# Starting the edge placement before the grid clear ends: separate buffers for the first two source rows, and a later clear wait on the Vector engine

A Trainium2 kernel in raw Bass, reviewed for correctness before it was run.

## The reference

~~~python
import numpy as np
import jax
import jax.numpy as jnp
def _softmax(x, axis=-1):
    return jax.nn.softmax(x, axis=axis)
def _gelu(x):
    return jax.nn.gelu(x, approximate=True)
def _silu(x):
    return jax.nn.silu(x)
def _sigmoid(x):
    return jax.nn.sigmoid(x)
def _layernorm(x, axis=-1, eps=1e-05):
    m = jnp.mean(x, axis=axis, keepdims=True)
    v = jnp.var(x, axis=axis, keepdims=True)
    return (x - m) / jnp.sqrt(v + eps)
def _scatter_add(tgt, idx, src, axis=0):
    return tgt.at[idx].add(src)
def _segment_sum(src, seg, n):
    return jax.ops.segment_sum(src, seg, n)
kernel_name = 'mk_gnn_preln_d2_gnn_r8_5d20ee'
def setup_inputs(seed: int=0):
    np.random.seed(seed)
    _w = jnp.asarray
    def _rec_inputs():
        import jax
        import jax.numpy as jnp
        _gk = jax.random.key(seed)
        x = -0.0007083 + 1.001 * jax.random.normal(jax.random.fold_in(_gk, 1), (6250, 48), jnp.float32)
        src = jax.random.randint(jax.random.fold_in(_gk, 2), (200000,), 0, 6250, jnp.int32)
        dst = jax.random.randint(jax.random.fold_in(_gk, 3), (200000,), 0, 6250, jnp.int32)
        _o = jnp.argsort(dst, stable=True)
        src = src[_o]
        dst = dst[_o]
        edge_attr_40 = jax.random.uniform(jax.random.fold_in(_gk, 12), (200000, 40), jnp.float32, 0.0, 1)
        edge_weight = jax.random.uniform(jax.random.fold_in(_gk, 14), (200000,), jnp.float32, 0.0, 7.99999)
        node_type_119 = jax.random.randint(jax.random.fold_in(_gk, 15), (6250,), 0, 119, jnp.int32)
        node_vec = jax.random.uniform(jax.random.fold_in(_gk, 16), (6250,), jnp.float32, 0.0, 3.99996)
        return (x, src, dst, edge_attr_40, edge_weight, node_type_119, node_vec)
    x, src, dst, edge_attr_40, edge_weight, node_type_119, node_vec = _rec_inputs()
    def _L0_gnn_setup():
        import jax, jax.numpy as jnp
        import numpy as np
        N = 6250
        E = 150000
        H = 48
        RBF = 40
        L = 4
        NELEM = 119
        G = 32
        CUT = 6.0
        def _ln(x, g, b):
            m = x.mean(-1, keepdims=True)
            v = ((x - m) ** 2).mean(-1, keepdims=True)
            return (x - m) * jax.lax.rsqrt(v + 1e-05) * g + b
        key = jax.random.key(seed)
        k = jax.random.split(key, 16)
        s = 0.1
        return {'h': jax.random.normal(k[0], (N, H), jnp.float32), 'edge_index': jax.random.randint(k[1], (2, E), 0, N), 'edge_attr': jax.random.uniform(k[2], (E, RBF), dtype=jnp.float32), 'distances': jax.random.uniform(k[3], (E,), dtype=jnp.float32) * 8.0, 'atom_z': jax.random.randint(k[4], (N,), 0, NELEM), 'node_mult': jax.random.uniform(k[5], (N,), dtype=jnp.float32) * 3.0 + 1.0, 'batch': jnp.sort(jax.random.randint(k[6], (N,), 0, 64)), 'Wq': jax.random.normal(k[7], (L, H, H), jnp.float32) * s, 'gq': jnp.ones((L, H), jnp.float32), 'bq': jnp.zeros((L, H), jnp.float32), 'Wk': jax.random.normal(k[8], (L, H, H), jnp.float32) * s, 'gk': jnp.ones((L, H), jnp.float32), 'bk': jnp.zeros((L, H), jnp.float32), 'Wm': jax.random.normal(k[9], (L, H, H), jnp.float32) * s, 'Wu': jax.random.normal(k[10], (L, 2 * H, H), jnp.float32) * s, 'go': jnp.ones((L, H), jnp.float32), 'bo': jnp.zeros((L, H), jnp.float32), 'F1W': jax.random.normal(k[11], (RBF, H), jnp.float32) * s, 'F1b': jnp.zeros((H,), jnp.float32), 'F2W': jax.random.normal(k[12], (H, H), jnp.float32) * s, 'F2b': jnp.zeros((H,), jnp.float32), 'gn': jnp.ones((H,), jnp.float32), 'bn': jnp.zeros((H,), jnp.float32), 'emb': jax.random.normal(k[13], (NELEM, G), jnp.float32) * 0.01, 'adapt': jax.random.normal(k[14], (G, G), jnp.float32) * 0.01}
    _L0_gnn_all = _L0_gnn_setup()
    _L0_gnn_in = {k: v for k, v in _L0_gnn_all.items() if k in ('Wq', 'gq', 'bq', 'Wk', 'gk', 'bk', 'Wm', 'Wu', 'go', 'bo', 'F1W', 'F1b', 'F2W', 'F2b', 'gn', 'bn', 'emb', 'adapt')}
    del _L0_gnn_all
    def _L1_gnn_setup():
        import jax, jax.numpy as jnp
        import numpy as np
        N = 12500
        E = 200000
        D = 48
        K = 5
        ALPHA = 0.8
        key = jax.random.key(seed)
        k1, k2 = jax.random.split(key)
        x = jax.random.normal(k1, (N, D), dtype=jnp.float32)
        edge_index = jax.random.randint(k2, (2, E), 0, N, dtype=jnp.int32)
        return {'x': x, 'edge_index': edge_index}
    _L1_gnn_all = _L1_gnn_setup()
    _L1_gnn_in = {k: v for k, v in _L1_gnn_all.items() if k in ()}
    del _L1_gnn_all
    return {'x': x, 'src': src, 'dst': dst, 'edge_attr_40': edge_attr_40, 'edge_weight': edge_weight, 'node_type_119': node_type_119, 'node_vec': node_vec, 'L0_gnn_Wq': _L0_gnn_in['Wq'], 'L0_gnn_gq': _L0_gnn_in['gq'], 'L0_gnn_bq': _L0_gnn_in['bq'], 'L0_gnn_Wk': _L0_gnn_in['Wk'], 'L0_gnn_gk': _L0_gnn_in['gk'], 'L0_gnn_bk': _L0_gnn_in['bk'], 'L0_gnn_Wm': _L0_gnn_in['Wm'], 'L0_gnn_Wu': _L0_gnn_in['Wu'], 'L0_gnn_go': _L0_gnn_in['go'], 'L0_gnn_bo': _L0_gnn_in['bo'], 'L0_gnn_F1W': _L0_gnn_in['F1W'], 'L0_gnn_F1b': _L0_gnn_in['F1b'], 'L0_gnn_F2W': _L0_gnn_in['F2W'], 'L0_gnn_F2b': _L0_gnn_in['F2b'], 'L0_gnn_gn': _L0_gnn_in['gn'], 'L0_gnn_bn': _L0_gnn_in['bn'], 'L0_gnn_emb': _L0_gnn_in['emb'], 'L0_gnn_adapt': _L0_gnn_in['adapt']}
def reference(x, src, dst, edge_attr_40, edge_weight, node_type_119, node_vec, L0_gnn_Wq, L0_gnn_gq, L0_gnn_bq, L0_gnn_Wk, L0_gnn_gk, L0_gnn_bk, L0_gnn_Wm, L0_gnn_Wu, L0_gnn_go, L0_gnn_bo, L0_gnn_F1W, L0_gnn_F1b, L0_gnn_F2W, L0_gnn_F2b, L0_gnn_gn, L0_gnn_bn, L0_gnn_emb, L0_gnn_adapt):
    import jax
    import jax.numpy as jnp
    def _L0_gnn_ref(h, edge_index, edge_attr, distances, atom_z, node_mult, batch, Wq, gq, bq, Wk, gk, bk, Wm, Wu, go, bo, F1W, F1b, F2W, F2b, gn, bn, emb, adapt):
        import jax, jax.numpy as jnp
        import numpy as np
        N = 6250
        E = 150000
        H = 48
        RBF = 40
        L = 4
        NELEM = 119
        G = 32
        CUT = 6.0
        def _ln(x, g, b):
            m = x.mean(-1, keepdims=True)
            v = ((x - m) ** 2).mean(-1, keepdims=True)
            return (x - m) * jax.lax.rsqrt(v + 1e-05) * g + b
        src, dst = (edge_index[0], edge_index[1])
        gate = jax.nn.silu(edge_attr @ F1W + F1b) @ F2W + F2b
        ei = emb[atom_z[src]]
        ej = emb[atom_z[dst]]
        gate = gate + (ei * (ej @ adapt)).sum(-1, keepdims=True)
        cw = jnp.where(distances < CUT, 0.5 * (jnp.cos(jnp.pi * distances / CUT) + 1.0), 0.0)
        mj = node_mult[dst]
        msg = gate * h[dst] * (cw * mj)[:, None]
        agg = jax.ops.segment_sum(msg, src, num_segments=N)
        tot = jnp.clip(jax.ops.segment_sum(mj, src, num_segments=N), 1e-08, None)
        h = _ln(h + agg / tot[:, None], gn, bn)
        logm = jnp.log(jnp.clip(node_mult, 1.0, None))
        for i in range(L):
            Q = _ln(h @ Wq[i], gq[i], bq[i])
            K = _ln(h @ Wk[i], gk[i], bk[i])
            qi = Q[src]
            kj = K[dst]
            score = (qi * kj).sum(-1) + 0.1 * (edge_attr * qi[:, :RBF]).sum(-1) + logm[dst]
            smax = jax.ops.segment_max(score, src, num_segments=N)
            es = jnp.exp(jnp.minimum(score - smax[src], 20.0))
            denom = jax.ops.segment_sum(es, src, num_segments=N)
            alpha = es / (denom[src] + 1e-10)
            m = h[dst] @ Wm[i]
            aggi = jax.ops.segment_sum(alpha[:, None] * m, src, num_segments=N)
            z = jnp.concatenate([h, aggi], axis=-1) @ Wu[i]
            z = jnp.where(z > 0, z, 0.01 * z)
            h = _ln(h + z, go[i], bo[i])
        return h
    def _L1_gnn_ref(x, edge_index):
        import jax, jax.numpy as jnp
        import numpy as np
        N = 12500
        E = 200000
        D = 48
        K = 5
        ALPHA = 0.8
        n = x.shape[0]
        loops = jnp.arange(n, dtype=edge_index.dtype)
        row = jnp.concatenate([edge_index[0], loops])
        col = jnp.concatenate([edge_index[1], loops])
        deg = jax.ops.segment_sum(jnp.ones(row.shape, x.dtype), col, num_segments=n)
        dinv = jnp.where(deg > 0, jax.lax.rsqrt(deg), jnp.zeros((), x.dtype))
        w = dinv[row] * dinv[col]
        def step(h, _):
            m = jax.ops.segment_sum(w[:, None] * h[row], col, num_segments=n)
            h = (1.0 - ALPHA) * m + ALPHA * x
            return (h, None)
        h, _ = jax.lax.scan(step, x, None, length=K)
        return h
    edge_index = jnp.stack([src, dst])
    batch0 = jnp.zeros((6250,), jnp.int32)
    h = jnp.maximum(_layernorm(x, axis=-1), 0.0)
    x = x + _L0_gnn_ref(h, edge_index, edge_attr_40, edge_weight, node_type_119, node_vec, batch0, L0_gnn_Wq, L0_gnn_gq, L0_gnn_bq, L0_gnn_Wk, L0_gnn_gk, L0_gnn_bk, L0_gnn_Wm, L0_gnn_Wu, L0_gnn_go, L0_gnn_bo, L0_gnn_F1W, L0_gnn_F1b, L0_gnn_F2W, L0_gnn_F2b, L0_gnn_gn, L0_gnn_bn, L0_gnn_emb, L0_gnn_adapt)
    h = jnp.maximum(_layernorm(x, axis=-1), 0.0)
    x = x + _L1_gnn_ref(h, edge_index)
    return x
_drawn_inputs = setup_inputs
def setup_inputs(seed=0):
    import zlib
    import numpy as np
    out = dict(_drawn_inputs(seed))
    spreads = {'L0_gnn_gq': (1.0, 0.2),
     'L0_gnn_bq': (0.0, 0.1),
     'L0_gnn_gk': (1.0, 0.2),
     'L0_gnn_bk': (0.0, 2.0),
     'L0_gnn_go': (1.0, 0.2),
     'L0_gnn_bo': (0.0, 0.1),
     'L0_gnn_F1b': (0.0, 0.716),
     'L0_gnn_F2b': (0.0, 0.1),
     'L0_gnn_gn': (1.0, 0.2),
     'L0_gnn_bn': (0.0, 0.1)}
    factors = {'L0_gnn_emb': 64.0, 'L0_gnn_adapt': 64.0}
    for name, (base, spread) in spreads.items():
        noise = np.random.default_rng([zlib.crc32(name.encode()), seed]).standard_normal(out[name].shape)
        drawn = base * np.exp(spread * noise) if base else spread * noise
        out[name] = jnp.asarray(drawn.astype(out[name].dtype))
    for name, factor in factors.items():
        out[name] = (out[name] * factor).astype(out[name].dtype)
    return out
~~~

## The kernel before

This version passed the check below.

Parts that the change does not touch are left out, as marked.

~~~python
from contextlib import ExitStack
import concourse.bass as bass
from concourse import mybir
F32, BF16, F16, FP8 = mybir.dt.float32, mybir.dt.bfloat16, mybir.dt.float16, mybir.dt.float8e4
I32, I16 = mybir.dt.int32, mybir.dt.int16
ALU, ACT, AX = mybir.AluOpType, mybir.ActivationFunctionType, mybir.AxisListType
ds = bass.ds
N, E, H, RBF, L, G, NELEM = 6250, 200000, 48, 40, 4, 32, 119
CUT, KSTEP, ALPHA = 6.0, 5, 0.8
P = 128
NB = -(-N // P)
TAIL = N - (NB - 1) * P
NPAD = NB * P
CAP = P
EP = 125
SPINS = 6
KEY_MID = 1568.0
KC = 2
FIRST_LAID, LAID_GAP = 36, 3
SR = 8
ET = E // EP
NS = 8
HG = 16
SC = ET // NS
JB = 8
CELLS = NB * NB
GRID = CELLS * P
NOV = E // P
NX = NOV + CELLS
SPILL = GRID + (NOV + 1) * P
SPARE, ZERO = NX, NOV
XW = 49
F_GATE = RBF
F_SRC, F_DST, F_CUT, F_BS, F_BD, RW = (RBF + H + i for i in range(6))
FW = H + 1 + 2 * G
LEAD, READY = 4, 8
GC = 7
NG = NB // GC
KW = H + 1
KS = 8
ONE8 = 0x38
DW = 2 * H + 1
GW = H + 1 + G
TW = KW + DW
BIG = 1e30
HALF_PI = 1.5707963267948966
ENGINES = ("sync", "tensor", "vector", "scalar", "gpsimd")
def build(nc, x, src, dst, edge_attr_40, edge_weight, node_type_119, node_vec, Wq, gq, bq, Wk, gk, bk, Wm, Wu, go,
          bo, F1W, F1b, F2W, F2b, gn, bn, emb, adapt, out):
    REC = nc.dram_tensor("edge_records", (SPILL + (P - EP) * SR * NS, RW), F32)
    KEYS = nc.dram_tensor("edge_keys", (SC, NS * EP), F16)
    SOURCES = nc.dram_tensor("edge_source_blocks", (2, SC, NS // 2 * EP), BF16)
    EXTRA = nc.dram_tensor("extra_records", ((NX + 1) * P, RW), F32)
    OHD = nc.dram_tensor("one_hots", (NB, 3, P, NG, GC * P // 4), F32)
    ATT = nc.dram_tensor("attributes", (NB, P, NG, GC * XW), F32)
    SLOT = nc.dram_tensor("slots_of_edges", (NB, P, 2 * NB * KS), BF16)
    LIST = nc.dram_tensor("extra_list", (P * 32, 5), I32)
    KINDS = nc.dram_tensor("kind_table", (NELEM, 2 * G), F32)
    ADJ = nc.dram_tensor("adjacency", (NG, P, NB, GC * P // 4), F32)
# ... lines 60 to 64 left out
    with ctx:
        def sem(name):
            return ctx.enter_context(nc.semaphore(name))
        order, turn, absorb = sem("order"), sem("turn"), sem("absorb")
        s_idx = sem("slots_done")
        s_gated = sem("first_records_gated")
        s_hot, s_bst = sem("first_place_hots"), sem("first_place_sources_marked")
        s_found, s_looked = sem("place_cells_counted_bases_found"), sem("place_bases_looked_up_and_step_before_done")
        s_kept, s_keys = sem("rows_in_dram"), [sem(f"key_rows_loaded_{k}") for k in range(2)]
        s_srcrows = [sem(f"source_rows_loaded_{k}") for k in range(2)]
        m_in, m_hid, m_act, m_out = (sem("mlp_" + n) for n in ("taken_sources_marked", "flipped_hidden", "activated_assembled", "multiplied"))
        s_scat = [sem(f"records_scattered_{k}") for k in range(4)]
        s_edges = [sem(f"edge_loads_{k}") for k in range(2)]
        s_flips, s_hdve = sem("kinds_keys_flipped_cells_counted"), sem("hist_dve")
        s_init, s_ends, s_clear = sem("weights_loaded"), sem("edge_ends_loaded"), sem("grid_cleared")
        s_aload = [sem(f"adj_loaded_{k}") for k in range(2)]
        s_apes, s_afold = sem("adj_multiplied"), sem("adj_folded")
# ... lines 82 to 153 left out
        def sb(stack, name, shape, dt=F32):
            return stack.enter_context(nc.sbuf_tensor(name, shape, dt))
        X = sb(ctx, "X", [P, NB, H])
        HA = sb(ctx, "HA", [P, NB, DW])
        HN, ACC = HA[:, :, 0:H], HA[:, :, H:DW]
        SMAX = sb(ctx, "SMAX", [P, NB])
        DEG = sb(ctx, "DEG", [P, NB])
        MULT = sb(ctx, "MULT", [P, NB])
        LOGM = sb(ctx, "LOGM", [P, NB])
        STAT = sb(ctx, "STAT", [P, 4, NB])
# ... lines 164 to 174 left out
        LP = sb(ctx, "LP", [P, 6, L, H])
        GN = sb(ctx, "GN", [P, 2, H])
        WQK = sb(ctx, "WQK", [H, L, 2 * H])
        WM = sb(ctx, "WM", [H, L, H])
        WU2 = sb(ctx, "WU2", [H, L, H])
        WUF = sb(ctx, "WUF", [2 * H, L, H])
# ... lines 181 to 185 left out
        psum = ctx.enter_context(nc.psum_tensor("psum", [P, 8 * 512], F32))
# ... lines 187 to 189 left out
        GT = sb(first, "GT", [P, 3, NB, FW], BF16)
        with first, scope() as st:
# ... lines 192 to 208 left out
            home = sb(st, "home", [EP, 3, NS])
            less_block = sb(st, "less_block", [P, 1])
            hist_space = sb(st, "hist_space", [P, NS * NB])
            hist = hist_space[0:NB, :].rearrange("p (s b) -> p s b", s=NS)
            base = sb(st, "base", [P, 4, 2, 2, NB])
            next_base = zeros[:, 0:16 * NB].rearrange("p (q s a b) -> p q s a b", q=4, s=2, a=2)
            bases = (base, next_base)
            source_rows = zeros[:, 16 * NB:16 * NB + 4 * EP].bitcast(BF16).rearrange("p (r e) -> p r e", r=2)
            src_t = key_rows[0:SC // 2, 0, 0:4 * NS // 2 * EP].bitcast(BF16).rearrange("p (c h e) -> p c h e", c=2, h=2)
            cell = sb(st, "cell", [NB, 6, NB])
            cell_i = sb(st, "cell_i", [NB, 2, NB], I32)
            hot_bs, hot_bd = sb(st, "hot_bs", [EP, 2, NB, HG], BF16), sb(st, "hot_bd", [EP, 2, NB, HG], BF16)
            one_bs = hot_bs[:, :, :, :].rearrange("p r b j -> p (r b j)")[:, 0:3 * NS * 64].rearrange("p (r s b) -> p r s b", r=3, s=NS)
            one_bd = hot_bd[:, :, :, :].rearrange("p r b j -> p (r b j)")[:, 0:3 * NS * NB].rearrange("p (r s b) -> p r s b", r=3, s=NS)
            bs_16, bd_16 = sb(st, "bs_16", [EP, ET], BF16), sb(st, "bd_16", [EP, ET], BF16)
            iota_space = sb(st, "iota_space", [P, NB * HG], BF16)
            iota_16 = iota_space[0:EP, :].rearrange("p (b j) -> p b j", j=HG)
            nears = (iota_space[:, 0:4 * EP], hist_space[:, 0:2 * EP].bitcast(BF16))
            one_bsT = sb(st, "one_bsT", [P, 2, 4 * EP])
            lower = sb(st, "lower", [EP, EP], F16)
            upper = sb(st, "upper", [NB, NB])
            ones49 = sb(st, "ones49", [NB, P])
            junk = sb(st, "junk", [EP, NS * EP], BF16)
            earlier = junk[0:NB, :].bitcast(F32)[:, 0:NS * NB].rearrange("p (s b) -> p s b", s=NS)
            look = sb(st, "look", [EP, NS, 2, NB])
            flat_look = look[:, :, :, :].rearrange("p s a b -> p (s a b)")
            EMB, embT, adapt_sb = flat_look[0:NELEM, 0:2 * G], flat_look[0:G, P:P + NELEM], flat_look[0:G, 2 * P:2 * P + G]
            kind_f, mult_f = flat_look[0:NB, 3 * P:4 * P], flat_look[0:NB, 4 * P:5 * P]
            kind_i = flat_look[0:NB, 5 * P:6 * P].bitcast(I32)
            found = sb(st, "found", [EP, NS, 2])
            rank = sb(st, "rank", [EP, 2, NS])
            slot_a, slot_b, slot_m = (sb(st, n, [EP, NS]) for n in ("slot_a", "slot_b", "slot_m"))
            slot_all = sb(st, "slot_all", [P, SR, NS], I32)
            slot_i = slot_all[0:EP, :, :]
            attr_in = sb(st, "attr_in", [EP, 2, NS, JB, RBF])
            attr_t = sb(st, "attr_t", [P, 2, 4 * EP])
            act_t = sb(st, "act_t", [P, 2, 4 * EP])
        with scope() as st:
            TT = sb(st, "TT", [P, 3, NB, TW], BF16)
            TS, TD = TT[:, :, :, 0:KW], TT[:, :, :, KW:TW]
            with scope() as s2:
                pair_t = sb(s2, "pair_t", [2 * H, 2, GC * P])
                node_t = sb(s2, "node_t", [H, 2, GC * P])
                Z = sb(s2, "Z", [P, NB, H])
# ... lines 253 to 255 left out
                WT = sb(s2, "WT", [P, NB, TW])
                z_stat = sb(s2, "z_stat", [P, 4, NB])
                qk_stat = sb(s2, "qk_stat", [P, 3, 2 * NB])
            with scope() as s2:
# ... lines 260 to 274 left out
                ES = sb(s2, "ES", [P, 2, 1])
# ... lines 276 to 327 left out
        with scope() as st:
            AJ = sb(st, "AJ", [P, 2, NB, GC * P], FP8)
# ... lines 330 to 345 left out
        def program(name, e):
# ... lines 347 to 353 left out
            def barrier(without=()):
                for who in ENGINES:
                    if who in without:
                        continue
                    if who == name:
                        e.wait_ge(order, count[0])
                        e.drain().then_inc(order, 1)
                    count[0] += 1
                if name not in without:
# ... lines 363 to 407 left out
            ITER = SC
# ... lines 409 to 433 left out
            def load_all():
                serial([
# ... lines 436 to 443 left out
                    v(lambda e: e.memset(rec_space[:, NB * FW:4 * NS * 2 * RW], 0.0)),
                    po(lambda e: e.iota(slot_all[:, :, :].rearrange("p r s -> p (r s)"), pattern=[[1, SR * NS]], base=SPILL - EP * SR * NS,
                                        channel_multiplier=SR * NS)),
                ])
                if name == "sync":
# ... lines 449 to 452 left out
                    for b in range(NB):
                        e.dma_start(rec_rows[b].rearrange("p (g w) -> p g w", g=3), zeros[:, :].unsqueeze(1).broadcast_to([P, 3, NB * RW // 3])).then_inc(s_clear, 16)
                    e.dma_start(rec_over[ZERO], zeros[:, 0:RW]).then_inc(s_clear, 16)
                if name == "scalar":
                    e.wait_ge(order, count[0])
# ... lines 458 to 462 left out
                steps = [
                    po(lambda e: e.iota(iota_i[:, :], pattern=[[1, P]], base=1, channel_multiplier=0)),
                    po(lambda e: e.iota(part_i[:, :], pattern=[[0, 1]], base=0, channel_multiplier=1)),
                    v(lambda e: e.tensor_copy(iota_f[:, :], iota_i[:, :])),
                    v(lambda e: e.tensor_copy(part_f[:, :], part_i[:, :])),
# ... lines 468 to 501 left out
            LOADS = 23
# ... lines 503 to 547 left out
            def mark_fields():
                if name == "vector":
                    e.wait_ge(s_ends, 16 * 3)
                serial([
                    v(lambda e: e.scalar_tensor_tensor(key_f[:, :], length, -1.0, length, ALU.mult, ALU.max)),
                    v(lambda e: e.tensor_scalar(key_f[:, :], key_f[:, :], CUT, None, ALU.min)),
                    a(lambda e: e.activation(key_f[:, :], key_f[:, :], ACT.Sin, bias=half_pi[0:EP, 0:1], scale=-2 * HALF_PI / CUT)),
                    v(lambda e: e.tensor_scalar(key_f[:, :], key_f[:, :], 0.5, 0.5, ALU.mult, ALU.add)),
                    v(lambda e: e.scalar_tensor_tensor(fields[:, :, 2], length, CUT, key_f[:, :], ALU.is_lt, ALU.mult)),
# ... lines 557 to 566 left out
                serial([
# ... lines 568 to 571 left out
                    v(lambda e: e.tensor_copy(ident_16[:, :], ident[0:EP, 0:EP])),
                    v(lambda e: e.tensor_scalar(less_block[:, :], part_f[:, :], 64.0, 64.0, ALU.is_ge, ALU.mult)),
                    v(lambda e: e.tensor_tensor(less_block[:, :], less_block[:, :], part_f[:, :], ALU.subtract)),
                ])
                if name == "tensor":
# ... lines 577 to 598 left out
            def count_cells():
# ... lines 600 to 608 left out
                if name == "vector":
# ... lines 610 to 621 left out
                    e.wait_ge(s_flips, groups + 4)
                else:
                    for g in range(groups):
                        lay_tables(g)
                if name == "scalar":
# ... lines 627 to 634 left out
                    for c in range(2):
                        e.dma_start(SOURCES[:, c * SC // 2:(c + 1) * SC // 2, :].rearrange("h i e -> i h e"), src_t[:, c, :, :]).then_inc(s_kept, 16)
                if name == "tensor":
                    for g in range(groups):
# ... lines 639 to 653 left out
                steps = [
# ... lines 655 to 669 left out
                    v(lambda e: e.memset(earlier[:, 0, :], 0.0)),
                    v(lambda e: e.memset(base[:, :, :, :, :], 0.0)),
                    v(lambda e: e.memset(hot_bs[:, :, :, :], 0.0)),
                ]
                for s in range(1, NS):
                    steps.append(v(lambda e, s=s: e.tensor_tensor(earlier[:, s, :], earlier[:, s - 1, :], hist[:, s - 1, :], ALU.add)))
                for s in range(2):
                    rows = slice(64 * s, 64 * s + NB)
                    steps.append(v(lambda e, s=s, rows=rows: e.tensor_copy(base[rows, :, s, 0, :], earlier[:, s::2, :])))
                    steps.append(v(lambda e, s=s, rows=rows: e.tensor_copy(base[rows, :, s, 1, :], before.unsqueeze(1).broadcast_to([NB, 4, NB]))))
                serial(steps)
            def extra_count(held, most):
# ... lines 682 to 695 left out
            def mlp_half(h):
# ... lines 697 to 701 left out
                def out_free():
                    if pair >= 4:
                        scattered(2 * pair - 8)
                        scattered(2 * pair - 7)
                out_ps = bank(7 if h % 2 else 2)[0:EP, 0:8 * H]
                def flip():
                    e.wait_ge(s_edges[batch % 2], 16 * (batch // 2 + 1))
# ... lines 709 to 723 left out
                def activate():
                    e.wait_ge(m_hid, hidden_at["hide", h])
                    if h >= 2:
                        e.wait_ge(m_out, multiplied_at["multiply", h - 2])
                    told(e.activation(act_t[0:64 + H, h % 2, :], bank(6)[0:64 + H, 0:4 * EP], ACT.Silu, bias=F1B[0:64 + H, 0:1]), m_act, activated_at, ("activate", h))
                def multiply():
                    e.wait_ge(m_act, activated_at["activate", h])
# ... lines 731 to 759 left out
                            if 0 <= h - back < READY:
                                mlp_step(h - back, stage)
                    if name == "scalar":
                        for stage, back in (("take", 0), ("activate", 1), ("assemble", 2)):
                            if 0 <= h - back < READY:
                                mlp_step(h - back, stage)
                    if name == "vector" and 0 <= h - 2 < READY:
                        mlp_step(h - 2, "cut_off")
            def place_edges():
                by_stream = lambda arr: arr[:, :].rearrange("p (s i) -> p s i", s=NS)
                found_ps = bank(0, 2)
                hist_ps = bank(3)[:, 0:8 * NB].rearrange("p (q s b) -> p q s b", q=4, s=2)
                mask = bank(4)[0:EP, 0:EP]
                pair_of = lambda hots, i, q: hots[:, i % 3, 2 * q:2 * q + 2, :].rearrange("p s b -> p (s b)")
                def load_keys(c):
                    if c >= 2:
                        e.wait_ge(s_looked, KC * (c - 1))
                    e.dma_start(key_rows[:, c % 2, :], KEYS[c * KC:(c + 1) * KC, :].rearrange("i e -> (i e)").partition_broadcast(EP)).then_inc(s_keys[c % 2], 16)
                def load_sources(i):
                    if i in (2, 3):
                        e.wait_ge(s_bst, 2 * (i - 2) + 1)
                    if i >= 4:
                        e.wait_ge(m_act, activated_at["near", i - 2])
                    e.dma_start(source_rows[:, i % 2, :], SOURCES[:, i, :].unsqueeze(1).broadcast_to([2, 64, 4 * EP])).then_inc(s_srcrows[i % 2], 16)
                if name == "scalar":
                    e.wait_ge(s_kept, 66)
                    e.wait_ge(s_clear, 16 * (NB + 1))
                    load_sources(0)
                    load_sources(1)
                    load_keys(0)
                    load_keys(1)
                if name == "sync":
                    load_edges(1)
                    for c in range(ITER // KC):
                        if c >= 1:
                            for i in range(c * KC, (c + 1) * KC):
                                load_sources(i)
                        if c >= 2:
                            load_keys(c)
                        if c % 4 == 3 and (c + 5) // 4 < ITER // JB:
                            load_edges((c + 5) // 4)
                if name == "tensor":
                    def count(i):
                        if i == 0:
                            e.wait_ge(s_hot, 1)
                        else:
                            e.wait_ge(s_looked, i)
                        for q in range(4):
                            e.matmul(hist_ps[:, q, :, :].rearrange("p s b -> p (s b)"), pair_of(one_bs, i, q), pair_of(one_bd, i, q), start=True, stop=True)
                    def find_bases(i):
                        if i < 2:
                            e.wait_ge(s_bst, 2 * i + 2)
                        else:
                            e.wait_ge(m_in, taken_at["mark", i])
                        for q in range(4):
                            o = (q // 2) * 512 + (q % 2) * 4 * NB
                            last = e.matmul(found_ps[0:EP, o:o + 4 * NB], one_bsT[:, i % 2, q * EP:(q + 1) * EP], bases[i % 2][:, q, :, :, :].rearrange("p s a b -> p (s a b)"),
                                            start=True, stop=True)
                        last.then_inc(s_found, 1)
                    count(0)
                    find_bases(0)
                    for i in range(ITER):
                        if i + 1 < ITER:
                            count(i + 1)
                            find_bases(i + 1)
                        mlp_step(i + LEAD + 1, "flip", READY)
                        mlp_step(i + LEAD, "hide", READY)
                        mlp_step(i + LEAD - 1, "multiply", READY)
                if name == "scalar":
                    def near_sources(i):
                        e.wait_ge(s_srcrows[i % 2], 16 * (i // 2 + 1))
                        if i in (2, 3):
                            e.wait_ge(s_bst, 2 * (i - 2) + 2)
                        if i >= 4:
                            e.wait_ge(m_in, taken_at["mark", i - 2])
                        return e.activation(nears[i % 2], source_rows[:, i % 2, :], ACT.Abs, bias=less_block[:, 0:1])
                    def mark_sources(i):
                        if i >= 2:
                            e.wait_ge(s_found, i - 1)
                        return e.activation(one_bsT[:, i % 2, :], nears[i % 2], ACT.Relu, bias=ones_f[:, 0:1], scale=-1.0)
                    for i in range(2):
                        near_sources(i).then_inc(s_bst, 1)
                        e.wait_ge(s_bst, 2 * i + 1)
                        mark_sources(i).then_inc(s_bst, 1)
                    for i in range(ITER):
                        mlp_step(i + LEAD, "take", READY)
                        if i + 2 < ITER:
                            told(near_sources(i + 2), m_act, activated_at, ("near", i + 2))
                        mlp_step(i + LEAD - 1, "activate", READY)
                        mlp_step(i + LEAD - 2, "assemble", READY)
                        if i + 2 < ITER:
                            e.wait_ge(m_act, activated_at["near", i + 2])
                            told(mark_sources(i + 2), m_in, taken_at, ("mark", i + 2))
                if name == "vector":
                    iota49 = iota_f[0:EP, 0:NB].unsqueeze(1).broadcast_to([EP, NS, NB])
                    def make_hots(i):
                        if i >= 3:
                            e.wait_ge(s_found, i - 2)
                        bsv = by_stream(bs_16)[:, :, i:i + 1].broadcast_to([EP, NS, NB])
                        bdv = by_stream(bd_16)[:, :, i:i + 1].broadcast_to([EP, NS, NB])
                        e.scalar_tensor_tensor(home[:, i % 3, :], by_stream(bs_16)[:, :, i], float(NB * P), by_stream(bd_16)[:, :, i], ALU.mult, ALU.add)
                        e.tensor_tensor(one_bs[:, i % 3, :, 0:NB], iota49, bsv, ALU.is_equal)
                        last = e.tensor_tensor(one_bd[:, i % 3], iota49, bdv, ALU.is_equal)
                        if i == 0:
                            last.then_inc(s_hot, 1)
                    def rank_stream(i, s):
                        if s == 0 and i % KC == 0:
                            e.wait_ge(s_keys[i // KC % 2], 16 * (i // KC // 2 + 1))
                        o = (i % KC) * NS * EP + s * EP
                        e.scalar_tensor_tensor(junk[:, s * EP:(s + 1) * EP], key_rows[:, i // KC % 2, o:o + EP], key_f[:, s * SC + i:s * SC + i + 1], mask,
                                                      ALU.is_equal, ALU.mult, accum_out=rank[:, i % 2, s:s + 1])
                    e.tensor_copy(mask, lower[:, :])
                    make_hots(0)
                    make_hots(1)
                    make_hots(2)
                    def move_on(i):
                        e.wait_ge(s_found, i + 1)
                        for s in range(2):
                            spot = lambda r: bases[r % 2][64 * s:64 * s + NB, :, s, 0, :]
                            e.tensor_tensor(spot(i + 1), spot(i), hist_ps[64 * s:64 * s + NB, :, s, :], ALU.add)
                    e.wait_ge(s_clear, 16 * (NB + 1))
                    for s in range(2):
                        e.tensor_copy(next_base[64 * s:64 * s + NB, :, s, 1, :], base[64 * s:64 * s + NB, :, s, 1, :])
                    move_on(0)
                    e.drain()
                    for s in range(NS):
                        rank_stream(0, s)
                    for i in range(ITER):
                        e.wait_ge(s_found, i + 1)
                        e.drain()
                        for h in range(2):
                            last = e.tensor_tensor(look[:, 4 * h:4 * h + 4, :, :], found_ps[0:EP, h * 512:h * 512 + 8 * NB].rearrange("p (s a b) -> p s a b", s=4, a=2),
                                                   one_bd[:, i % 3, 4 * h:4 * h + 4, :].unsqueeze(2).broadcast_to([EP, 4, 2, NB]), ALU.mult)
                        last.then_inc(s_looked, 1)
                        more = [0]
                        def rank_more(n):
                            for s in range(more[0], more[0] + n):
                                if i + 1 < ITER:
                                    rank_stream(i + 1, s)
                            more[0] += n
                        rank_more(2)
                        e.drain()
                        e.tensor_reduce(found[:, :, :], look[:, :, :, :], AX.X, ALU.add)
                        rank_more(2)
                        e.drain()
                        e.tensor_tensor(slot_m[:, :], rank[:, i % 2, :], found[:, :, 0], ALU.add)
                        rank_more(1)
                        e.drain()
                        e.scalar_tensor_tensor(slot_a[:, :], slot_m[:, :], float(NB), home[:, i % 3, :], ALU.mult, ALU.add)
                        e.scalar_tensor_tensor(slot_b[:, :], slot_m[:, :], float(1 - NB), found[:, :, 1], ALU.mult, ALU.add)
                        rank_more(1)
                        e.drain()
                        e.scalar_tensor_tensor(slot_b[:, :], slot_m[:, :], float(CAP), slot_b[:, :], ALU.is_ge, ALU.mult)
                        rank_more(2)
                        if i >= SR:
                            scattered(i - SR)
                        e.drain()
                        e.tensor_tensor(slot_i[:, i % SR, :], slot_a[:, :], slot_b[:, :], ALU.add).then_inc(s_idx, 1)
                        if i + 1 < ITER - 1:
                            move_on(i + 1)
                        if i + 3 < ITER:
                            make_hots(i + 3)
                        mlp_step(i + LEAD - 2, "cut_off", READY)
                if name == "gpsimd":
                    e.wait_ge(s_clear, 16 * (NB + 1))
                    for i in range(ITER):
                        e.wait_ge(s_idx, i + 1)
                        if i % 2 == 0:
                            e.wait_ge(m_act, activated_at["assemble", i + 1])
                        if i >= 4:
                            scattered(i - 4)
                        for s in range(NS):
                            e.indirect_dma_start(REC[:, :], bass.IndirectOffsetOnAxis(ap=slot_all[:, i % SR, s:s + 1], axis=0),
                                                 rec_rings[:, (i // 2) % 4, s, i % 2, :], None).then_inc(s_scat[i % 4], 16)
                    for i in range(ITER - 4, ITER):
                        scattered(i)
                barrier()
# ... lines 937 to 974 left out
            def layer_nodes(done, ahead):
# ... lines 976 to 986 left out
                qk_view = projected.rearrange("p c (k h) -> p c k h", k=2)
                gain_in, shift_in = (GN[:, 0, :], GN[:, 1, :]) if done is None else (LP[:, 4, done, :], LP[:, 5, done, :])
                f0, m0, q0 = NG * folds[0], NG * mixes[0], NG * tables[0]
                mixing, tabling = done is not None, ahead is not None
# ... lines 991 to 1002 left out
                if name == "tensor":
                    def spin(spot):
                        e.matmul(spot[:, 0:2 * P], ident8[:, :], ident[:, :].bitcast(BF16), start=True, stop=True)
                        for _ in range(SPINS - 1):
                            multiply_again(spot[:, 0:2 * P], ident8[:, :], ident[:, :].bitcast(BF16), start=True, stop=True)
                    def flip_pairs(t):
                        if mixing:
# ... lines 1010 to 1041 left out
                if name == "vector":
# ... lines 1043 to 1048 left out
                    def centre(t):
                        z, mean = Z[:, tile(t), :], z_stat[:, 0, tile(t)]
                        if mixing:
# ... lines 1052 to 1054 left out
                            link(e.tensor_tensor(z, z, HN[:, tile(t), :], ALU.add))
                        else:
                            e.wait_ge(n_average, f0 + t + 1)
                            link(e.tensor_tensor(z, ACC[:, tile(t), 0:H], HN[:, tile(t), :], ALU.add))
# ... lines 1059 to 1087 left out
                    if mixing:
                        link(e.tensor_scalar(STAT[:, 2, :], ACC[:, :, H], 1e-10, None, ALU.add))
                    else:
                        link(e.tensor_scalar(STAT[:, 2, :], ACC[:, :, H], 1e-8, None, ALU.max))
                    if tabling:
# ... lines 1093 to 1097 left out
                if name == "scalar":
# ... lines 1099 to 1113 left out
                    def deviation(t):
                        e.wait_ge(n_var, f0 + t + 1)
                        e.activation(z_stat[:, 2, tile(t)], z_stat[:, 1, tile(t)], ACT.Sqrt, bias=small_var[:, 0:1], scale=1.0 / H).then_inc(n_dev, 1)
                    def flat_nodes(t):
                        if tabling:
# ... lines 1119 to 1128 left out
                    def qk_deviation(t):
                        if tabling:
                            e.wait_ge(q_var, q0 + t + 1)
                            e.activation(qk_stat[:, 1, qk_cols(t)], qk_stat[:, 0, qk_cols(t)], ACT.Sqrt, bias=small_var[:, 0:1], scale=1.0 / H).then_inc(q_dev, 1)
                    def keep_own(t):
                        if tabling:
# ... lines 1135 to 1172 left out
            def bd_of(bd, k, n=1):
                return slice(bd + k, bd + k + n) if isinstance(bd, int) else ds(bd, n)
            def build_one_hots(n, ohg):
                spots = bank(0, 2)
# ... lines 1177 to 1184 left out
                ]
            def gather(n, spot, hot, rows, width):
                return t(many([lambda e, c=c, k=k: e.matmul(spot(c), hot[:, c, :], rows(c, k)[:, 0:width], start=k == 0, stop=k == 2)
                               for c in range(n) for k in range(3)]))
            def stage_src(bs):
# ... lines 1190 to 1195 left out
            def dst_rows(bd):
                return (lambda c, k: TD[:, k, bd + c, :]) if isinstance(bd, int) else (lambda c, k: td_row[:, k, :])
            src_rows = lambda c, k: ts_row[:, k, :]
            def scatter(n, hots, vals, spot):
                return t(many([lambda e, c=c: e.matmul(spot, hots[:, c, :], vals[:, c, :], start=c == 0, stop=c == n - 1) for c in range(n)]))
            d_spot = lambda c: bank(2, 2)[:, c * P:c * P + DW]
            d_all = lambda n: bank(2, 2)[:, 0:GC * P].rearrange("p (c w) -> p c w", w=P)[:, 0:n, :]
# ... lines 1203 to 1236 left out
            def extra_chunks(body, held, most, take=plain_chunk):
                barrier()
                n = extra_count(held, most)
                with e.If(n > 0):
                    with e.Fori(0, n) as j:
                        take(j)
                        bs = e.value_load(rec[0:1, 0, F_BS:F_BS + 1].bitcast(I32), min_val=0, max_val=NB - 1)
                        bd = e.value_load(rec[0:1, 0, F_BD:F_BD + 1].bitcast(I32), min_val=0, max_val=NB - 1)
                        in_turn([(who, lambda e: e.drain(), 1) for who in ENGINES])
                        in_turn(body(bs, bd))
                    in_turn_end()
                barrier()
            def gate_row(b, p, now=True, then=True):
# ... lines 1250 to 1252 left out
                ring = lambda k: (b * NG + k) % 4
                par = lambda k: p if k >= 0 else 1 - p
                cols = lambda k: slice(of(k) * GC, (of(k) + 1) * GC)
                wide_b = bank(2, 2)
# ... lines 1257 to 1275 left out
                def stages(plan):
                    for g in range(NG):
                        for lag, fn in plan:
                            if now if g - lag >= 0 else then:
                                fn(g - lag)
                if name == "sync":
# ... lines 1282 to 1413 left out
                if name == "scalar":
# ... lines 1415 to 1426 left out
                    def take_dst(k):
                        until(dst_flipped, k)
                        e.copy(degrees[:, b if k >= 0 else b - 1, cols(k)], dst_counts)
                        take_hot(1, dst_flipped, dst_bytes, dst_taken)(k)
                    def take_same(k):
                        until(same_made, k)
                        until(ranked, k - 2)
                        e.activation(same[:, buf(k), :, :], cells(wide_b), ACT.Relu, bias=less_own[:, 0:1], saturate=False).then_inc(same_taken.sem, 1)
                    def copy_src(k):
                        until(looked_up, k)
# ... lines 1437 to 1490 left out
            def list_extra():
                barrier()
                is_bad, before, spot, spare = (bad[:, k] for k in range(4))
                spot_i, hi_i, lo_i = (bad_i[:, k] for k in range(3))
                place, early, to, of = (list_f[:, k] for k in range(4))
                at = lambda ap, n: ap.unsqueeze(2).broadcast_to([NB, NB, n])
                count_to = lambda n: iota_f[0:NB, 0:n].unsqueeze(1).broadcast_to([NB, NB, n])
                serial([
# ... lines 1499 to 1506 left out
                    v(lambda e: e.tensor_scalar(n_all[0:1, 0:1], bank(2)[0:1, 0:1], extra_f[0:1, 0:1], None, ALU.add)),
                    v(lambda e: e.tensor_scalar(spot, before, bank(1)[0:NB, 0:1], extra_f[0:NB, 0:1], ALU.add, ALU.add)),
                    v(lambda e: e.tensor_tensor(spot, spot, is_bad, ALU.mult)),
                    v(lambda e: e.tensor_scalar(spot_i, spot, 1.0, None, ALU.subtract)),
                    v(lambda e: e.tensor_scalar(hi_i, spot_i, 5, None, ALU.logical_shift_right)),
                    v(lambda e: e.tensor_scalar(lo_i, spot_i, 31, None, ALU.bitwise_and)),
# ... lines 1513 to 1547 left out
            def running_max(n, hots, score):
                return [a(lambda e: e.activation(os32[:, 0:n, :], hots[:, 0:n, :], ACT.Copy, bias=-BIG, scale=BIG))] + [
                    v(lambda e, c=c: e.scalar_tensor_tensor(runmax[:, :], os32[:, c, :], score(c), runmax[:, :], ALU.add, ALU.max)) for c in range(n)]
            def row_max(bs):
# ... lines 1552 to 1584 left out
            def attention_row(b, p, rows=range(4), ahead=True):
# ... lines 1586 to 1589 left out
                D = lambda g, c: bank(2 * buf(g), 2)[:, c * P:c * P + DW]
                Dall = lambda g: bank(2 * buf(g), 2)[:, 0:GC * P].rearrange("p (c w) -> p c w", w=P)
                Q = lambda g, c: bank(4 + buf(g))[:, c * KW:(c + 1) * KW]
# ... lines 1593 to 1596 left out
                SLOTS = KS * 3
# ... lines 1598 to 1601 left out
                def loaded(what, back=0):
                    e.wait_ge(what, loads[par(back)] * 16 + (0 if back else 16))
                if name == "sync":
                    def next_recs(h):
# ... lines 1606 to 1700 left out
                if name == "vector":
# ... lines 1702 to 1714 left out
                    def cut_scores(h, back=0):
# ... lines 1716 to 1718 left out
                        part = slice(0, 3 * GC) if h == 0 else slice(3 * GC, NB)
                        e.wait_ge(scored.sem, nth(scored, 3 if h == 0 else NG, back))
                        e.tensor_tensor(score[:, w, part, 1], score[:, w, part, 0], score_high[:, w, part, 0], ALU.subtract).then_inc(score_rest.sem, 1)
                        e.wait_ge(score_rest.sem, nth(score_rest, h + 1, back))
# ... lines 1723 to 1805 left out
                if name == "gpsimd":
# ... lines 1807 to 1810 left out
                    def place(i, back=0):
# ... lines 1812 to 1814 left out
                        if i == 0:
                            loaded(s_slots[w], back)
                        e.wait_ge(sliced.sem, nth(sliced, 1 if i == 0 else 2, back))
                        e.wait_ge(slotted.sem, nth(slotted, i + 1, back + 1))
                        n = n_trio(i)
# ... lines 1820 to 1917 left out
            TILES = KSTEP * NG
# ... lines 1919 to 2023 left out
def kernel(x, src, dst, edge_attr_40, edge_weight, node_type_119, node_vec, L0_gnn_Wq, L0_gnn_gq, L0_gnn_bq, L0_gnn_Wk,
# ... lines 2025 to 2038 left out
    args = {name: nc.dram_tensor(f"in_{name}", a.shape, mybir.dt.from_np(a.dtype), kind="ExternalInput").ap()
            for name, a in arrays.items()}
    out = nc.dram_tensor("out", (N, H), F32, kind="ExternalOutput").ap()
# ... lines 2042 to 2045 left out
~~~

## The change

The `zeros` space feeds the DMAs that clear the record grid, and it also hosts `source_rows` and `next_base`, so edge placement could not begin until every clear had landed. The change loads source rows 0 and 1 into `first_rows`, which overlays the not yet used second slot of `one_bsT`. The Vector engine's `s_clear` wait moves behind the slot computation of trip 0. `load_sources(2)`, the first user of `source_rows`, now carries the clear wait, and the first `s_looked` increment moves to `move_on(0)`.

~~~diff
--- before.py
+++ after.py
@@ -224,8 +224,9 @@
             iota_space = sb(st, "iota_space", [P, NB * HG], BF16)
             iota_16 = iota_space[0:EP, :].rearrange("p (b j) -> p b j", j=HG)
             nears = (iota_space[:, 0:4 * EP], hist_space[:, 0:2 * EP].bitcast(BF16))
             one_bsT = sb(st, "one_bsT", [P, 2, 4 * EP])
+            first_rows = one_bsT[:, 1, :].bitcast(BF16).rearrange("p (r e) -> p r e", r=2)
             lower = sb(st, "lower", [EP, EP], F16)
             upper = sb(st, "upper", [NB, NB])
             ones49 = sb(st, "ones49", [NB, P])
             junk = sb(st, "junk", [EP, NS * EP], BF16)
@@ -774,17 +775,18 @@
                 def load_keys(c):
                     if c >= 2:
                         e.wait_ge(s_looked, KC * (c - 1))
                     e.dma_start(key_rows[:, c % 2, :], KEYS[c * KC:(c + 1) * KC, :].rearrange("i e -> (i e)").partition_broadcast(EP)).then_inc(s_keys[c % 2], 16)
+                def rows_of(i):
+                    return (first_rows if i < 2 else source_rows)[:, i % 2, :]
                 def load_sources(i):
-                    if i in (2, 3):
-                        e.wait_ge(s_bst, 2 * (i - 2) + 1)
+                    if i == 2:
+                        e.wait_ge(s_clear, 16 * (NB + 1))
                     if i >= 4:
                         e.wait_ge(m_act, activated_at["near", i - 2])
-                    e.dma_start(source_rows[:, i % 2, :], SOURCES[:, i, :].unsqueeze(1).broadcast_to([2, 64, 4 * EP])).then_inc(s_srcrows[i % 2], 16)
+                    e.dma_start(rows_of(i), SOURCES[:, i, :].unsqueeze(1).broadcast_to([2, 64, 4 * EP])).then_inc(s_srcrows[i % 2], 16)
                 if name == "scalar":
                     e.wait_ge(s_kept, 66)
-                    e.wait_ge(s_clear, 16 * (NB + 1))
                     load_sources(0)
                     load_sources(1)
                     load_keys(0)
                     load_keys(1)
@@ -831,17 +833,19 @@
                         if i in (2, 3):
                             e.wait_ge(s_bst, 2 * (i - 2) + 2)
                         if i >= 4:
                             e.wait_ge(m_in, taken_at["mark", i - 2])
-                        return e.activation(nears[i % 2], source_rows[:, i % 2, :], ACT.Abs, bias=less_block[:, 0:1])
+                        return e.activation(nears[i % 2], rows_of(i), ACT.Abs, bias=less_block[:, 0:1])
                     def mark_sources(i):
                         if i >= 2:
                             e.wait_ge(s_found, i - 1)
                         return e.activation(one_bsT[:, i % 2, :], nears[i % 2], ACT.Relu, bias=ones_f[:, 0:1], scale=-1.0)
-                    for i in range(2):
-                        near_sources(i).then_inc(s_bst, 1)
-                        e.wait_ge(s_bst, 2 * i + 1)
-                        mark_sources(i).then_inc(s_bst, 1)
+                    near_sources(0).then_inc(s_bst, 1)
+                    e.wait_ge(s_bst, 1)
+                    mark_sources(0).then_inc(s_bst, 1)
+                    near_sources(1).then_inc(s_bst, 1)
+                    e.wait_ge(s_bst, 3)
+                    mark_sources(1).then_inc(s_bst, 1)
                     for i in range(ITER):
                         mlp_step(i + LEAD, "take", READY)
                         if i + 2 < ITER:
                             told(near_sources(i + 2), m_act, activated_at, ("near", i + 2))
@@ -875,23 +879,20 @@
                     def move_on(i):
                         e.wait_ge(s_found, i + 1)
                         for s in range(2):
                             spot = lambda r: bases[r % 2][64 * s:64 * s + NB, :, s, 0, :]
-                            e.tensor_tensor(spot(i + 1), spot(i), hist_ps[64 * s:64 * s + NB, :, s, :], ALU.add)
-                    e.wait_ge(s_clear, 16 * (NB + 1))
-                    for s in range(2):
-                        e.tensor_copy(next_base[64 * s:64 * s + NB, :, s, 1, :], base[64 * s:64 * s + NB, :, s, 1, :])
-                    move_on(0)
-                    e.drain()
+                            last = e.tensor_tensor(spot(i + 1), spot(i), hist_ps[64 * s:64 * s + NB, :, s, :], ALU.add)
+                        return last
                     for s in range(NS):
                         rank_stream(0, s)
                     for i in range(ITER):
                         e.wait_ge(s_found, i + 1)
                         e.drain()
                         for h in range(2):
                             last = e.tensor_tensor(look[:, 4 * h:4 * h + 4, :, :], found_ps[0:EP, h * 512:h * 512 + 8 * NB].rearrange("p (s a b) -> p s a b", s=4, a=2),
                                                    one_bd[:, i % 3, 4 * h:4 * h + 4, :].unsqueeze(2).broadcast_to([EP, 4, 2, NB]), ALU.mult)
-                        last.then_inc(s_looked, 1)
+                        if i:
+                            last.then_inc(s_looked, 1)
                         more = [0]
                         def rank_more(n):
                             for s in range(more[0], more[0] + n):
                                 if i + 1 < ITER:
@@ -914,8 +915,13 @@
                         if i >= SR:
                             scattered(i - SR)
                         e.drain()
                         e.tensor_tensor(slot_i[:, i % SR, :], slot_a[:, :], slot_b[:, :], ALU.add).then_inc(s_idx, 1)
+                        if i == 0:
+                            e.wait_ge(s_clear, 16 * (NB + 1))
+                            for s in range(2):
+                                e.tensor_copy(next_base[64 * s:64 * s + NB, :, s, 1, :], base[64 * s:64 * s + NB, :, s, 1, :])
+                            move_on(0).then_inc(s_looked, 1)
                         if i + 1 < ITER - 1:
                             move_on(i + 1)
                         if i + 3 < ITER:
                             make_hots(i + 3)
~~~

## The check

The check is the build for the chip, then a run in the instruction-level simulator with its race detector on. The run must end, and the outputs must be finite and agree with the reference within bounds. The ways it can end:

A. it passes
B. a data race: two accesses to the same memory (SBUF, PSUM or DRAM) that nothing orders, a PSUM bank conflict among them
C. a semaphore race: a wait that different increments can meet, or an increment or clear that is not ordered with a wait and can change what the wait sees
D. deadlock or hang: instructions wait on each other for ever, whether the build finds the cycle, the simulator stops, or the run times out
E. NaN or inf turns up in an output or on the way
F. wrong values: finite, but they differ from the reference by more than the check allows
G. a read of memory that was never written or still holds another tile's data, or an access out of bounds
H. the build refuses the kernel: no space, an operand or instruction that the hardware rules do not allow, or a check of the builder such as low-precision accumulation
I. the chip stops the program with an error

## The review, before the run

**Source-row loads across two queues (least trust).** Loads 0 and 1 are issued by Scalar after `e.wait_ge(s_kept, 66)`. Loads 2 onward are issued by Sync.

Before, load 2 waited for `s_bst >= 1`, which `near_sources(0)` posts. That one wait carried at least these three orders:
- `source_rows[:, 0]` was free again.
- Load 0 had landed, because `near_sources(0)` waits for `s_srcrows[0] >= 16`.
- The SOURCES rows were in DRAM, because load 0 follows Scalar's `s_kept` wait.

Now load 2 has only `if i == 2: e.wait_ge(s_clear, 16 * (NB + 1))`. The 50 clear DMAs are shown issued by Sync itself, so this wait says nothing about Scalar. The new buffers replace only the first of the three orders.

- DRAM: Scalar writes SOURCES in two DMAs that post `s_kept`. Sync's load 2 reads `SOURCES[:, 2, :]`, inside the first of those writes. In the code shown, only Scalar waits for `s_kept`. Sync reaches load 2 after `load_edges(1)` and the clear wait, so nothing visible orders the write before the read. Load 3 has the same gap. A drain on Scalar or an `order` step would not cover the write either, because neither waits for Scalar's DMAs.
- Semaphore: loads 0 and 2 both add 16 to `s_srcrows[0]`, and loads 1 and 3 to `s_srcrows[1]`. With load 2 unordered against load 0, the `>= 16` wait of `near_sources(0)` could be met by a mix of increments. The Trainium skill's DMA page warns of exactly this for two in-flight DMAs sharing a semaphore.

The clear is long: 49 copies of 128 × 4557 floats, about 114 MB. Load 2 therefore probably runs well after load 0 and the values would come out right, but elapsed time is not an ordering. The DRAM read precedes load 2's increment, so the data race should show first. The hidden body of `load_edges` could hold an ordering wait. For a first fill of `attr_in[:, 1]`, a wait on Scalar's later work is unlikely.

**`first_rows` overlay: safe.** `one_bsT[:, 1, :]` is 500 fp32, which is 1000 bf16 or two rows of 500, matching the load. `mark_sources(1)` overwrites both rows only after `e.wait_ge(s_bst, 3)`, by which time both `near_sources` calls have read them. The unrolled startup keeps the old order.

**`source_rows` against the clear: safe.** Loads 2 and 3 follow the `s_clear` wait in Sync's program order. Loads from 4 onward still wait for `near` of `i - 2`.

**`next_base`: safe.** Vector waits for `s_clear` before both copies and `move_on(0)`. `find_bases(1)` follows `count(1)`, which waits for `s_looked >= 1`, now posted by the last add of `move_on(0)`.

**`s_looked` counts: safe.** Trip 0 posts once from `move_on(0)`, and every later trip posts once from `look`. The total per trip is unchanged, so `count(i)` and `load_keys(c)` see the same numbers.

**PSUM: safe.** `count(1)` rewrites `hist_ps` after `move_on(0)` has read it. `find_bases(1)` rewrites `found_ps` after trip 0's `look`, which is earlier on the same Vector stream.

**Dropped drain: safe.** `move_on(1)` reads what `move_on(0)` wrote. It waits for `s_found >= 2`, which follows `count(1)` and hence `s_looked >= 1`.

**Deadlock: none found.** Trip 0's look needs `find_bases(0)`, which needs `s_bst >= 2` and `s_hot`. `move_on(1)` needs `find_bases(1)`, which needs `s_bst >= 4` and the new increment posted just before. None waits on a later step of its own engine.

**Numerics and shapes.** The values, dtypes and arithmetic are unchanged.

Chances: A 23%, B 41%, C 27%, D 2%, E 1%, F 2%, G 2%, H 1%, I 1%.

Forecast: B.

## The result

The version failed with a data race.

~~~text
RaceCondition: Single-core race (core 0)
READ(edge_source_blocks) without proper synchronization with prior op WRITE(edge_source_blocks) that updates rows_in_dram to 50, but this READ only waited on rows_in_dram >= 34. Both are SDMA packets (numbered per (queue, engine) ring, over the whole run, in the order their producers registered them): prior is packets on HWDGE queue of Activation (qActDynamicHW) engines 0,1,2,3,4,5,6,7,8,9 (#33 on engine 0); current is packets on HWDGE queue of SP (qSPDynamicHW) engines 0,1 (#54 on engine 0): different DMA queues, and nothing but a waited semaphore orders packets across queues. Remedy: wait th [cut]
Prior Instruction I-199458 : ACT DMACopy wait:S[rows_in_dram]>=34 out=[dt.bfloat16@edge_source_blocks_set:[[500, 100], [100000, 2], [1, 500]]] in=[dt.bfloat16@key_rows_set:[[4000, 100], [500, 2], [1, 500]]] queue=qActDynamicHW mode=Copy oob_is_err=True cce_op=AluOpType.bypass single_packet=False ant_dge_precooked=True  update:S[rows_in_dram]+=16
Current Instruction I-137 :  SP DMACopy wait:S[grid_cleared]>=800 out=[dt.bfloat16@zeros_set+1568:[[3038, 128], [1, 1], [1, 500]]] in=[dt.bfloat16@edge_source_blocks_set+1000:[[100000, 2], [0, 64], [1, 500]]] queue=qSPDynamicHW mode=Copy oob_is_err=True cce_op=AluOpType.bypass single_packet=False ant_dge_precooked=False  update:S[source_rows_loaded_0]+=16
~~~

## The repair

A later version passed the same check. Against the failing version:

~~~diff
--- before.py
+++ after.py
@@ -774,19 +774,22 @@
                 pair_of = lambda hots, i, q: hots[:, i % 3, 2 * q:2 * q + 2, :].rearrange("p s b -> p (s b)")
                 def load_keys(c):
                     if c >= 2:
                         e.wait_ge(s_looked, KC * (c - 1))
                     e.dma_start(key_rows[:, c % 2, :], KEYS[c * KC:(c + 1) * KC, :].rearrange("i e -> (i e)").partition_broadcast(EP)).then_inc(s_keys[c % 2], 16)
                 def rows_of(i):
                     return (first_rows if i < 2 else source_rows)[:, i % 2, :]
                 def load_sources(i):
                     if i == 2:
+                        e.wait_ge(s_kept, 66)
                         e.wait_ge(s_clear, 16 * (NB + 1))
+                    if i in (2, 3):
+                        e.wait_ge(s_bst, 2 * (i - 2) + 1)
                     if i >= 4:
                         e.wait_ge(m_act, activated_at["near", i - 2])
                     e.dma_start(rows_of(i), SOURCES[:, i, :].unsqueeze(1).broadcast_to([2, 64, 4 * EP])).then_inc(s_srcrows[i % 2], 16)
                 if name == "scalar":
                     e.wait_ge(s_kept, 66)
                     load_sources(0)
                     load_sources(1)
                     load_keys(0)
                     load_keys(1)
@@ -876,18 +879,19 @@
                     make_hots(0)
                     make_hots(1)
                     make_hots(2)
                     def move_on(i):
                         e.wait_ge(s_found, i + 1)
                         for s in range(2):
                             spot = lambda r: bases[r % 2][64 * s:64 * s + NB, :, s, 0, :]
                             last = e.tensor_tensor(spot(i + 1), spot(i), hist_ps[64 * s:64 * s + NB, :, s, :], ALU.add)
                         return last
+                    e.drain()
                     for s in range(NS):
                         rank_stream(0, s)
                     for i in range(ITER):
                         e.wait_ge(s_found, i + 1)
                         e.drain()
                         for h in range(2):
                             last = e.tensor_tensor(look[:, 4 * h:4 * h + 4, :, :], found_ps[0:EP, h * 512:h * 512 + 8 * NB].rearrange("p (s a b) -> p s a b", s=4, a=2),
                                                    one_bd[:, i % 3, 4 * h:4 * h + 4, :].unsqueeze(2).broadcast_to([EP, 4, 2, NB]), ALU.mult)
                         if i:
~~~

## Which parts matter

Each of these was run through the same check:

- only the part of the repair at lines 783 to 784 (from `e.wait_ge(s_clear, 16 * (NB + 1))`) of the failing version: failed with a data race ("RaceCondition: Single-core race (core 0) / READ(psum) without proper synchronization with prior op WRITE(psum) which is DVE instruction #309, but this READ is only synchronized with DVE instructions through #308. / Prior Instruction I-167878 : DVE TensorCopy wait:S[order]>=115 out=[dt.float32@psum_set+2048:[[4096, 125], [1, 125]]] in=[dt.float16@lower_set:[[125, 125], [1, 125]]] ")
- only the part of the repair at lines 885 to 885 (from `for s in range(NS):`) of the failing version: failed with a data race, as before

## Why

**The reported race.** The two SDMA packets in the message can be tied to lines of code.

- The write is the first of Scalar's two SOURCES copies in `count_cells`. Its output `[[500, 100], [100000, 2], [1, 500]]` at offset 0 is rows 0 to 99 of both halves, since SC // 2 is 100 and a half holds 200 × 500 elements. It takes `rows_in_dram` from 34 to 50, and the second copy takes it to 66.
- The read is `load_sources(2)` on Sync. Offset 1000 is 2 × 500, so i is 2. Its destination `zeros_set+1568` is `source_rows[:, 0]`, because 16 × NB fp32 words are 1568 bf16 elements.
- The read carries only `wait:S[grid_cleared]>=800`, which is 16 × 50 from the new `if i == 2` branch.

Before the change, load 2 waited for `s_bst >= 1`. `near_sources(0)` posts that increment, and Scalar issues it after `e.wait_ge(s_kept, 66)`. Sync therefore learned through `s_bst` that both SOURCES copies had landed.

The change treated that wait as protecting only the reuse of the row buffer, and `first_rows` made that reuse go away. With the wait gone, Sync is known to be past 34 only. Where Sync gets the 34 is in lines left out. The write and the read sit on different queues and no wait of the read covers the write, so nothing orders the read after it.

**A second race behind it.** The change also moved `move_on(0)` into trip 0 and dropped the `e.drain()` after it, both of which stood between `e.tensor_copy(mask, lower[:, :])` and `rank_stream(0, s)`. `mask` is `bank(4)`, and 4 × 512 is the `psum_set+2048` of the second message. `rank_stream` reads `mask`, while its only wait is `s_keys`, a DMA semaphore. The first drain in trip 0 comes after `rank_stream(0, s)` has been issued for all eight streams.

**The repair.** The runs of parts decide.

- With the load waits alone, the check reports the PSUM race in place of the SOURCES race.
- The drain alone still fails with a data race, "as before".
- Together they pass, so both parts are needed.

Both are cures, since they add real ordering. `s_kept >= 66` covers both SOURCES copies. The `s_bst` wait puts loads 2 and 3 behind `near_sources(0)` and `near_sources(1)`, and so behind loads 0 and 1, which share their semaphores. The drain makes the `mask` write complete before it is read.

**Not settled.** The two waits inside the load part were not run apart. The `s_bst` wait alone gave Sync enough order over SOURCES in the earlier passing version, so the `s_kept` wait may be redundant beside it (not run). With `s_kept` alone, the sharing of `s_srcrows` by loads 0 and 2 would remain, and whether the checker objects to that was not run.

The `first_rows` overlay, the moved `s_looked` increment and the unrolled `near_sources` and `mark_sources` calls stayed in the passing version. They are not part of the fault.

## On a chip

The SOURCES race could do harm: the Trainium skill's DMA page says only a completion semaphore orders one DMA after another, so load 2 could fetch stale source blocks and place edges in wrong slots, though whether the grid clear in practice always ends later is not shown. The `mask` race is less likely to show, because the skill's VectorE page measured that one intervening Vector instruction removed the stale reads in the cases it tried, and the `make_hots` calls put nine between the copy and the first `rank_stream`; no chip run is shown.

## The review in hindsight

The forecast was right, and the deciding step was listing orders that the removed `s_bst` wait had carried. That list included "The SOURCES rows were in DRAM, because load 0 follows Scalar's `s_kept` wait", and the review then saw that the clear wait replaces none of it. It named the same write, the same read and the same i as the tool.

There is one real flaw. "Dropped drain: safe" is wrong, as the run with only the load waits shows. The review asked only what `move_on(1)` reads from `move_on(0)`, and assumed that this pair was all the drain protected.

Looking up from the removed line to the earlier Vector writes would have shown `e.tensor_copy(mask, lower[:, :])`. Looking down shows `rank_stream(0, s)` reading `mask`, with three `make_hots` calls between but no drain, and no wait except the one on `s_keys`. The line "PSUM: safe" covered `hist_ps` and `found_ps` but left out `mask`, which is also in PSUM.

## What to carry to other kernels

When a wait or drain is removed because its buffer has moved, list every order it carried, including those inherited from waits earlier on the posting engine, and find a new carrier for each. A DMA moved out from behind another engine's semaphore also loses what that engine had waited for, such as a DRAM write on another queue. For a removed drain, check every earlier read or write of that engine against every later read or write up to the next drain, not only the neighbouring instructions. A first race report can hide a second one, so check the rest of the same change as well.
